# A change to a kernel

A Trainium2 kernel in raw Bass. Each change is traced through the code before it is run; then its result is given, and at the end why.

## The inputs

From the reference program:

~~~python
kernel_name = 'mk_xattn_ffn_d1_seqx_r2_272f84'
~~~

The reference program's inputs, by name, type and shape:

~~~text
x: float32 [2, 1024, 2048]
ctx_4096: float32 [2, 2048, 2048]
L0_xattn_x1_scale: float32 [1]
L0_xattn_x1_zp: float32 [1]
L0_xattn_x2_scale: float32 [1]
L0_xattn_x2_zp: float32 [1]
L0_ffn_W_base: float32 [2048, 2048]
L0_ffn_b_base: float32 [2048]
L0_ffn_W_router: float32 [8, 2048]
L0_ffn_lora_A: float32 [8, 16, 2048]
L0_ffn_lora_B: float32 [8, 2048, 16]
~~~

## The kernel

This version passes the check below. Parts that the changes do not touch are left out, as marked.

~~~python
import concourse.bass as bass
from concourse import mybir
from contextlib import ExitStack
FP32 = mybir.dt.float32
FP16 = mybir.dt.float16
I32 = mybir.dt.int32
U8 = mybir.dt.uint8
ALU = mybir.AluOpType
ACT = mybir.ActivationFunctionType
AX = mybir.AxisListType
P = 128
BATCH = 2
TOKENS = 1024
D = 2048
KT = D // P
JT = D // P
CH = 512
NC = TOKENS // CH
# ... lines 19 to 33 left out
HALF = KT // 2
PAIRS = KT // 2
STEPS = BATCH * JT
GROUPS = [[0, 1, 2]] + [[n] for n in range(3, JT)] + [[JT, JT + 1]] + [[n] for n in range(JT + 2, STEPS)]
ORDER = [(0, 0), (1, 0), (0, 1), (2, 0), (1, 1), (2, 1), (0, 2), (1, 2), (2, 2)]
ORDER += [(n, c) for g in GROUPS[1:] for c in range(NCH) for n in g]
POS = {nc_: i for i, nc_ in enumerate(ORDER)}
ROWS = BATCH * TT
EXPONENT = 0x7F800000
UNITS = JT // 2
PRODUCTS = 7
# ... lines 45 to 50 stand in the diff
QUARTERS = [(0, 0), (1, 1), (0, 1), (1, 0)]
TAKES = 7
QUARTER_AT = [0, 3, 5, 6]
FREED = [0, 1, 2, 3, 5, 6, 7]
def xattn_ffn(nc, x, xT, ctx, s1, z1, s2, z2, w_t, w_n, bias, ar, b_t, outT):
    es = ExitStack()
    with es:
# ... lines 58 to 65 left out
        def small(name, shape, dtype=FP32):
            n = 1
            for d in shape[1:]:
                n *= d
            return place(name, shape, dtype, take(name, n * (2 if dtype == FP16 else 4)))
        XB = [take(f"xb{b}", JT * 2 * TOKENS * 2) for b in range(BATCH)]
        Q = take("q", KT * QW * 2)
        C = take("c", 2 * KT * P * 4)
        CR = take("cr", NQ * KT * P * 2)
        CU = take("cu", KT * P)
        ACC = take("acc", TOKENS * 4)
        XT = take("xt", 3 * TOKENS * 4)
        x2p = [place(f"x2p{b}", [P, JT, 2, TOKENS], FP16, XB[b]) for b in range(BATCH)]
# ... lines 79 to 88 left out
        xt = [place(f"xt{s}", [P, TOKENS], FP32, XT + s * TOKENS * 4) for s in range(3)]
# ... lines 90 to 93 left out
        w_r = place("w_r", [P, D // 2], FP32, Q + 4 * KT * P * 2 + 2 * HALF * P * 4)
# ... lines 95 to 102 left out
        xd = [place(f"xd{s}", [P, TOKENS], FP32, C + s * TOKENS * 4) for s in range(2)]
# ... lines 104 to 106 left out
        meanB = place("meanB", [P, TOKENS], FP32, CR + TOKENS * 4)
        shiftB = place("shiftB", [P, TOKENS], FP32, CR + 2 * TOKENS * 4)
        HW_AT = [CU, XT]
        hwT = [[place(f"hwT{b}_{h}", [P, TOKENS], FP16, HW_AT[b] + h * TOKENS * 2) for h in range(2)] for b in range(BATCH)]
        TAIL = CU + 2 * TOKENS * 2
        b_f = [place(f"b_f{s}", [P, P], FP32, TAIL + s * P * 4) for s in range(2)]
# ... lines 113 to 126 left out
        stats = [small(f"stats{s}", [P, 4, 6]) for s in range(2)]
        mv = [small(f"mv{s}", [P, 2]) for s in range(2)]
        mean1 = small("mean1", [P, BATCH * TT])
        std1 = small("std1", [P, BATCH * TT])
        lnt = small("lnt", [P, 2, 8])
        par = small("par", [P, 25])
        asum = small("asum", [P, AR])
        nat = small("nat", [P, 2, BATCH * TT])
        nv = small("nv", [P, BATCH, 8, TT])
        bnd = small("bnd", [P, TT])
        red = small("red", [P, 4])
        spread = small("spread", [P, 2 * P])
        colt = small("colt", [P, 2])
# ... lines 140 to 146 stand in the diff
        wsum = small("wsum", [P, JT])
        lsc = small("lsc", [P, 4])
        lsc2 = small("lsc2", [P, 2, 2])
        usc = small("usc", [P, 2, 5])
        xsT = small("xsT", [P, 1])
        h_max = small("h_max", [P, 2])
        h_exp = small("h_exp", [P, 2])
        hsc = small("hsc", [P, BATCH, 2])
# ... lines 155 to 162 left out
        xs = small("xs", [P, 2, 2])
        asc = small("asc", [P, 2])
        assert at["top"] <= nc.sbuf_usable_end, (at["top"], nc.sbuf_usable_end)
# ... lines 166 to 172 stand in the diff
            return es.enter_context(nc.semaphore(name))
        par_landed = sem("par_landed")
# ... lines 175 to 177 left out
        rows_landed = [[sem(f"rows_landed{b}_{s}") for s in range(ROW_SLOTS[b])] for b in range(BATCH)]
# ... lines 179 to 194 left out
        col_added = sem("col_added")
        xt_landed = [sem(f"xt_landed{s}") for s in range(3)]
        x_stored = [sem(f"x_stored{s}") for s in range(3)]
# ... lines 198 to 219 left out
        b_step = sem("b_step")
# ... lines 221 to 225 left out
        h_turned = sem("h_turned")
        h_split = sem("h_split")
        g_step = sem("g_step")
# ... lines 229 to 238 stand in the diff
        w_out = sem("w_out")
        w_in = sem("w_in")
# ... lines 241 to 243 left out
        g_ready = sem("g_ready")
        g_taken = sem("g_taken")
        u_step = sem("u_step")
        u_ready = sem("u_ready")
        stored = [sem(f"stored{s}") for s in range(4)]
        xr_landed = [sem(f"xr_landed{s}") for s in range(4)]
        lsc_ready = sem("lsc_ready")
        lora_taken = sem("lora_taken")
        xd_landed = sem("xd_landed")
# ... lines 253 to 256 left out
        xd_stored = sem("xd_stored")
        xd_back = [sem(f"xd_back{s}") for s in range(4)]
# ... lines 259 to 278 left out
        def base_bank(m):
            return bank[(5, 7, 6, 0)[m % 4]]
# ... lines 281 to 287 left out
        def product_bank(i, p):
            return bank[PRODUCT_BANK[(PRODUCTS * i + p) % 5]]
        def w_of(i, p, part):
            s = (PRODUCTS * i + p) % W_SLOTS
            if s < HOLES:
                return x2p[1][:, 2 * s:2 * s + 2, part, CH:TOKENS]
            return w_slot[s - HOLES][:, part, :, :]
        first, second = slice(0, CH), slice(CH, TOKENS)
        X_OF = [(x2p[1], 0, first), (x2p[1], HALF, first), (x2p[0], 0, first), (x2p[0], HALF, second),
                (x2p[0], 0, second), (x2p[1], HALF, second), (x2p[0], HALF, first)]
        XD_AT = [2, 3, 4, 6]
        def x_of(p, k, part):
# ... lines 300 to 311 stand in the diff
            def load_rows(T):
                b = T // TT
# ... lines 314 to 320 left out
                sp.dma_start(ctx_f[n % 2][:, :], ctx[n // JT, n % JT, :, :, :].rearrange("p k n -> p (k n)")).then_inc(ctx_landed[n % 2], 16)
            def load_xt(n):
# ... lines 323 to 329 stand in the diff
            sp.wait_ge(par_landed, 16 * 4)
            load_rows(1)
# ... lines 332 to 345 left out
            load_ctx(3)
            load_rows(TT + 1)
# ... lines 348 to 365 stand in the diff
                sp.dma_start(w_r[:, :], w_n[j * P:(j + 1) * P, s * (D // 2):(s + 1) * (D // 2)]).then_inc(wr_landed, 16)
            def load_wf(j):
                for s in range(2):
                    if j:
                        sp.wait_ge(w_lo, 2 * j - 1 + s)
                    sp.dma_start(w_f[s][:, :, :], w_t[j, :, s * HALF:(s + 1) * HALF, :]).then_inc(wf_landed[s], 16)
            def load_b(j):
                if j >= 2:
                    sp.wait_ge(b_step, 4 * j - 4)
                sp.dma_start(b_f[j % 2][:, :], b_t[:, j * P:(j + 1) * P]).then_inc(b_landed[j % 2], 16)
# ... lines 376 to 392 stand in the diff
                sp.dma_start(outT[j * P:(j + 1) * P, b * TOKENS + c * CH:b * TOKENS + (c + 1) * CH], u[m % 4][:, :]).then_inc(stored[m % 4], 16)
            def load_xd(k):
                if k:
                    sp.wait_ge(xd_lo, 2 * k)
                else:
                    sp.wait_ge(h_turned, 2 * NC)
                    sp.wait_ge(h_spread, 2)
# ... lines 400 to 406 stand in the diff
                    sp.dma_start(xd_kept[k + UNITS * s, :, :, :], xd_p[s][:, :, :]).then_inc(xd_stored, 16)
            def load_wq(i, s):
                if i == 0:
                    sp.wait_ge(xd_stored, 32 * UNITS)
                elif s == 0:
                    sp.wait_ge(s_lo, PRODUCTS * (i - 1) + 5)
                elif s == 1:
                    sp.wait_ge(s_lo, PRODUCTS * (i - 1) + 6)
                elif s == 2:
                    sp.wait_ge(wq_sum, 4 * i)
                else:
                    sp.wait_ge(s_lo, PRODUCTS * i)
                sp.dma_start(w_q[s][:, :, :].rearrange("p h c -> p (h c)"),
                             w_t[i + UNITS * (s // 2), :, (s % 2) * HALF:(s % 2 + 1) * HALF, :].rearrange("p k o -> p (k o)")
                             ).then_inc(wq_landed[s], 16)
            def load_b2(i):
                if i:
                    sp.wait_ge(b2_step, 4 * i)
                else:
                    sp.wait_ge(b_step, 4 * JT)
                for s in range(2):
                    j = i + UNITS * s
                    sp.dma_start(b_f[s][:, :], b_t[:, j * P:(j + 1) * P]).then_inc(b2_landed[s], 16)
            sp.wait_ge(y_ready, len(ORDER))
            load_wr(0, 0)
            load_wf(0)
            load_wr(0, 1)
            sp.wait_ge(stat_ready, BATCH)
            load_b(0)
            load_b(1)
            load_wr(1, 0)
# ... lines 438 to 490 stand in the diff
                    load_x(m + 4)
                    load_b2(i + 1)
                if i + 2 < UNITS:
                    load_wq(i + 2, 0)
                store(m + 1)
                if i + 1 < UNITS:
                    load_x(m + 5)
                if i + 2 < UNITS:
                    load_wq(i + 2, 2)
                    load_wq(i + 2, 1)
                    load_wq(i + 2, 3)
# ... lines 502 to 505 left out
            for s in range(4):
                sp.wait_ge(stored[s], 16 * (OUTS // 4))
        @block.scalar
        def _(act):
            A = nc.scalar
            for i, src in enumerate((s1, z1, s2, z2)):
                act.dma_start(par[:, i:i + 1], src.rearrange("(a b) -> a b", a=1).to_broadcast([P, 1])).then_inc(par_landed, 16)
            act.wait_ge(ones_set, 1)
            A.activation(colt[:, 0:1], onesF[:, :], ACT.Sqrt)
            def ln_std_of(T):
                act.wait_ge(ln_var, T + 1)
                A.activation(std1[:, T:T + 1], lnt[:, T % 2, 0:1], ACT.Sqrt).then_inc(ln_std, 1)
# ... lines 518 to 531 left out
            def ctx_bytes_of(n):
# ... lines 533 to 535 left out
                A.activation(ctx_u[:, :], ctx_f[n % 2][:, :], ACT.Identity, bias=Z2, scale=IS2).then_inc(ctx_bytes, 1)
            def col_add_of(n):
                act.wait_ge(col_ready, n + 1)
                act.wait_ge(y_taken, POS[n, NCH - 1] + 1)
                A.activation(xt[n % 3][:, :], xt[n % 3][:, :], ACT.Identity, bias=colt[:, n % 2:n % 2 + 1]).then_inc(col_added, 1)
            def hi_of(n):
                b, j = n // JT, n % JT
                act.wait_ge(col_added, n + 1)
# ... lines 544 to 549 stand in the diff
                A.activation(pair[2][:, :], xt[n % 3][:, :], ACT.Square).then_inc(sq_done, 1)
            ln_std_of(0)
# ... lines 552 to 568 left out
            for n in range(STEPS):
# ... lines 570 to 575 left out
                if n + 4 < STEPS:
# ... lines 577 to 580 left out
                    ln_copy(T)
                if n == JT + 7:
# ... lines 583 to 592 stand in the diff
                    act.wait_ge(g_ready, NC * (j - 1))
                for s in range(2):
                    act.wait_ge(wf_landed[s], 16 * (j + 1))
                    A.activation(w_p[j % 2][0][:, s * HALF:(s + 1) * HALF, :], w_f[s][:, :, :], ACT.Copy,
                                 scale=wsc[:, j, 0, 0:1]).then_inc(w_hi, 1)
            def lora_of(m):
                act.wait_ge(g_ready, m + 1)
                if m >= 2:
                    act.wait_ge(u_ready, m - 1)
                b, j, c = out_at(m)
# ... lines 603 to 609 left out
                A.activation(sq[m % 2][:, :], lora_bank(m)[:, :], ACT.Copy, scale=by).then_inc(lora_taken, 1)
            def xd_high(k):
                act.wait_ge(xd_ready, k + 1)
                if k:
                    act.wait_ge(xd_stored, 32 * k)
                for s in range(2):
                    A.activation(xd_p[s][:, 0, :], xd[s][:, :], ACT.Copy, scale=xsT[:, 0:1]).then_inc(xd_hi, 1)
            def s_high(i, k):
                p, s, by = MADE[k]
                g = PRODUCTS * i + p
                act.wait_ge(us_ready, i + 1)
                if k in SUMS:
                    act.wait_ge(wq_sum, 4 * i + SUMS.index(k) + 1)
                else:
                    act.wait_ge(wq_landed[s], 16 * (i + 1))
                if g >= W_SLOTS:
# ... lines 626 to 632 stand in the diff
            def p1_copy(i):
                act.wait_ge(product, PRODUCTS * i + 1)
                if i:
                    act.wait_ge(c_taken, TAKES * i - 5)
                A.activation(p1c[:, :], product_bank(i, 0)[:, :], ACT.Copy).then_inc(p1_copied, 1)
            w_sums(0)
            w_high(0)
            for b in range(BATCH):
                act.wait_ge(nat_step, 4 * b + 3)
                A.activation(nv[:, b, 2, :], nv[:, b, 1, :], ACT.Sqrt).then_inc(nat_std, 1)
                act.wait_ge(route_step, 14 * b + 10)
                A.activation(ex[:, :, :], logit[:, :, :], ACT.Exp).then_inc(route_exp, 1)
                act.wait_ge(nat_turned, b + 1)
# ... lines 646 to 670 stand in the diff
                if more:
                    s_high(i + 1, 0)
                    s_high(i + 1, 1)
                p1_copy(i)
                lora_of(m)
                if more:
                    s_high(i + 1, 2)
                    s_high(i + 1, 3)
                    s_high(i + 1, 4)
                lora_of(m + 1)
                if more:
                    s_high(i + 1, 5)
# ... lines 683 to 687 left out
        def _(dve):
            V = nc.vector
            def ln_stats_of(T):
# ... lines 691 to 703 left out
                V.tensor_scalar(lnt[:, s, 0:1], mv[s][:, 1:2], EPS, None, ALU.add).then_inc(ln_var, 1)
            def ln_scale_of(T):
# ... lines 706 to 711 left out
                V.tensor_scalar(lnt[:, s, 3:4], lnt[:, s, 2:3], -0.5, 1.5, ALU.mult, ALU.add).then_inc(ln_newton, 1)
# ... lines 713 to 716 left out
                V.scalar_tensor_tensor(lnt[:, s, 5:6], mv[s][:, 0:1], lnt[:, s, 6:7], Z1, ALU.mult, ALU.add).then_inc(ln_scale, 1)
            def bound(b):
# ... lines 719 to 722 left out
                V.scalar_tensor_tensor(bnd[:, :], std1[:, b * TT:(b + 1) * TT], SQRT_D, bnd[:, :], ALU.mult, ALU.add).then_inc(bound_step, 1)
                dve.wait_ge(bound_step, v + 2)
                V.tensor_reduce(red[:, 0:1], bnd[:, :], AX.X, ALU.max).then_inc(bound_step, 1)
                dve.wait_ge(bound_step, v + 3)
                V.tensor_scalar(red[:, 1:2], red[:, 0:1], YB, 1e-30, ALU.add, ALU.max).then_inc(bound_step, 1)
                dve.wait_ge(bound_step, v + 4)
                V.tensor_copy(spread[:, 0:P], red[:, 1:2].to_broadcast([P, P])).then_inc(bound_wide, 1)
            def xscale(b):
                dve.wait_ge(bound_turned, b + 1)
                V.tensor_reduce(red[:, 2:3], bound_bank(b), AX.X, ALU.max).then_inc(bound_step, 1)
# ... lines 733 to 736 left out
                V.tensor_scalar(xs[:, b, 1:2], red[:, 2:3], 2.0 ** -14, None, ALU.mult).then_inc(nat_prev, 1)
                dve.wait_ge(nat_prev, b + 1)
                V.tensor_scalar(xs[:, b, 0:1], red[:, 3:4], 2.0 ** 14, None, ALU.mult).then_inc(xscale_ready, 1)
            def ctx_ready_of(n):
# ... lines 741 to 743 left out
                V.tensor_scalar(ctx_q[n % NQ][:, :, :].rearrange("p k n -> p (k n)"), ctx_u[:, :], LO2, None, ALU.add).then_inc(ctx_ready, 1)
# ... lines 745 to 824 left out
            def ar_bound():
# ... lines 826 to 828 left out
                V.tensor_reduce(red[:, 0:1], ar_f[:, :, :], AX.XY, ALU.max, apply_absolute_value=True).then_inc(ar_max, 1)
# ... lines 830 to 832 left out
                V.tensor_copy(spread[:, 0:P], red[:, 1:2].to_broadcast([P, P])).then_inc(bound_wide, 1)
            def ar_scale():
                dve.wait_ge(bound_turned, 3)
                V.tensor_reduce(red[:, 2:3], bound_bank(2), AX.X, ALU.max).then_inc(ar_max, 1)
# ... lines 837 to 864 left out
            for n in range(3, STEPS):
# ... lines 866 to 897 left out
                    ar_scale()
                if n == JT + 8:
# ... lines 900 to 923 stand in the diff
                V.tensor_scalar(wsc[:, j, 0, :], w_exp[:, 1, :], 2.0 ** 14, None, ALU.mult).then_inc(w_scaled, 1)
                dve.wait_ge(w_scaled, j + 1)
                if j >= 2:
                    dve.wait_ge(g_ready, NC * (j - 1))
                V.tensor_scalar(b_p[j % 2][0][:, :], b_f[j % 2][:, :], wsc[:, j, 0, 1:2], None, ALU.mult).then_inc(b_step, 1)
                dve.wait_ge(b_step, 4 * j + 3)
                V.scalar_tensor_tensor(b_p[j % 2][1][:, :], b_f[j % 2][:, :], wsc[:, j, 0, 1:2], b_p[j % 2][0][:, :],
                                       ALU.mult, ALU.subtract).then_inc(b_step, 1)
            def lora_scale_of(j):
                V.tensor_tensor(lsc[:, j % 4:j % 4 + 1], wsc[:, j, 1, 1:2], hsc[:, 0, 1:2], ALU.mult).then_inc(lsc_ready, 1)
            def w_low(j):
                for s in range(2):
                    dve.wait_ge(w_hi, 2 * j + s + 1)
                    V.scalar_tensor_tensor(w_p[j % 2][1][:, s * HALF:(s + 1) * HALF, :].rearrange("p k o -> p (k o)"),
# ... lines 938 to 945 stand in the diff
            V.tensor_copy(asum[:, :], bank[7][:, 64:64 + AR])
            V.tensor_copy(nat[:, :, :].rearrange("p a g -> p (a g)"), bank[7][:, 0:2 * BATCH * TT]).then_inc(nat_prev, 1)
# ... lines 948 to 950 left out
            def natural(b):
                g = slice(b * TT, (b + 1) * TT)
                v = 4 * b - 1
                dve.wait_ge(h_ready, (b + 1) * TT)
                for q, n in enumerate(H_BANKS[b]):
# ... lines 956 to 959 left out
                V.tensor_scalar(nv[:, b, VE, :], nat[:, 1, g], 1.0 / D, EPS, ALU.mult, ALU.add).then_inc(nat_step, 1)
# ... lines 961 to 972 left out
                V.tensor_scalar(nv[:, b, MR, :], nv[:, b, MR, :], -0.5, 1.5, ALU.mult, ALU.add).then_inc(route_step, 1)
# ... lines 974 to 980 left out
                V.tensor_scalar(tile1[:, 0, :], nv[:, b, RS, :], xs[:, b, 1:2], asc[:, 1:2], ALU.mult, ALU.mult).then_inc(route_step, 1)
                dve.wait_ge(route_step, w + 5)
                V.memset(red[:, 2:3], 0.0).then_inc(nat_ready, 1)
            def route(b):
                w = 14 * b
                for t in range(TT):
                    h = h_tile(b, t)
                    if t == 0 and b > 0:
                        dve.wait_ge(h_turned, NC * b)
# ... lines 990 to 995 left out
                V.tensor_tensor(logit[:, :, :], logit[:, :, :],
                                tile1[:, 0, :].unsqueeze(2).to_broadcast([P, TT, E]), ALU.mult).then_inc(route_step, 1)
# ... lines 998 to 1002 left out
                V.tensor_reduce(tile1[:, 1, :], logit[:, :, :], AX.X, ALU.max).then_inc(route_step, 1)
                dve.wait_ge(route_step, w + 8)
                V.tensor_tensor(eq[:, :, :, :], eq[:, :, :, :], lower[:, :, :].unsqueeze(1).to_broadcast([P, TT, E, E]), ALU.mult).then_inc(route_step, 1)
                dve.wait_ge(route_step, w + 9)
                V.tensor_tensor(gt[:, :, :, :], gt[:, :, :, :], eq[:, :, :, :], ALU.add)
                V.tensor_tensor(logit[:, :, :], logit[:, :, :],
                                tile1[:, 1, :].unsqueeze(2).to_broadcast([P, TT, E]), ALU.subtract).then_inc(route_step, 1)
# ... lines 1010 to 1017 left out
                V.tensor_reduce(tile1[:, 0, :], ex[:, :, :], AX.X, ALU.add).then_inc(route_step, 1)
# ... lines 1019 to 1023 left out
                V.tensor_tensor(ex[:, :, :], ex[:, :, :], tile1[:, 1, :].unsqueeze(2).to_broadcast([P, TT, E]), ALU.mult).then_inc(hw_step, 1)
# ... lines 1025 to 1028 left out
            def h_bound_of(b):
                dve.wait_ge(hw_ready, b + 1)
                V.tensor_reduce(h_max[:, 0:1], cent[:, :, :, :].rearrange("p t e r -> p (t e r)"), AX.X, ALU.max,
                                apply_absolute_value=True).then_inc(h_step, 1)
# ... lines 1033 to 1035 left out
                V.tensor_copy(h_wide[:, :], h_max[:, 1:2].to_broadcast([P, P])).then_inc(h_bound, 1)
            def h_scale_of(b):
                dve.wait_ge(h_spread, b + 1)
                V.tensor_reduce(h_exp[:, 0:1], h_bound_bank(b), AX.X, ALU.max).then_inc(h_step, 1)
# ... lines 1040 to 1042 left out
                V.reciprocal(h_exp[:, 1:2], h_exp[:, 0:1])
                V.tensor_scalar(hsc[:, b, 1:2], h_exp[:, 0:1], 2.0 ** -14, None, ALU.mult).then_inc(h_step, 1)
                dve.wait_ge(h_step, 6 * b + 5)
                V.tensor_scalar(hsc[:, b, 0:1], h_exp[:, 1:2], 2.0 ** 14, None, ALU.mult).then_inc(h_step, 1)
                dve.wait_ge(h_step, 6 * b + 6)
            def h_split_of(b):
                for c in range(NC):
                    t = slice(c * CH, (c + 1) * CH)
                    n = NC * b + c
                    dve.wait_ge(h_turned, n + 1)
                    V.tensor_scalar(hwT[b][0][:, t], h_turned_bank(b, c)[:, :], hsc[:, b, 0:1], None, ALU.mult).then_inc(h_split, 1)
                    dve.wait_ge(h_split, 2 * n + 1)
                    V.scalar_tensor_tensor(hwT[b][1][:, t], h_turned_bank(b, c)[:, :], hsc[:, b, 0:1], hwT[b][0][:, t],
                                           ALU.mult, ALU.subtract).then_inc(h_split, 1)
# ... lines 1057 to 1067 stand in the diff
            h_bound_of(1)
            w_scale_of(1)
            lora_scale_of(1)
            w_low(1)
            h_scale_of(1)
            h_split_of(1)
            V.tensor_scalar(xsT[:, 0:1], xs[:, 1, 0:1], 0.25, None, ALU.mult)
            def out_of(m, src, by):
# ... lines 1076 to 1096 stand in the diff
                dve.wait_ge(xd_step, 3 * k + 1)
                V.tensor_tensor(xd[0][:, CH:TOKENS], xd[0][:, CH:TOKENS], xd[0][:, 0:CH], ALU.subtract).then_inc(xd_step, 1)
                dve.wait_ge(xd_step, 3 * k + 2)
                V.tensor_tensor(xd[0][:, 0:CH], xd[1][:, CH:TOKENS], xd[0][:, 0:CH], ALU.add).then_inc(xd_step, 1)
                dve.wait_ge(xd_step, 3 * k + 3)
                V.tensor_tensor(xd[1][:, 0:CH], xd[1][:, 0:CH], xd[0][:, 0:CH], ALU.subtract).then_inc(xd_ready, 1)
            def xd_low(k):
                for s in range(2):
                    dve.wait_ge(xd_hi, 2 * k + s + 1)
                    V.scalar_tensor_tensor(xd_p[s][:, 1, :], xd[s][:, :], xsT[:, 0:1], xd_p[s][:, 0, :], ALU.mult, ALU.subtract).then_inc(xd_lo, 1)
            def unit_scale(i):
                r = usc[:, i % 2, :]
                if i >= 2:
                    dve.wait_ge(s_hi, PRODUCTS * (i - 1))
                V.tensor_tensor(r[:, 0:1], wsc[:, i, 1, 0:1], wsc[:, i + UNITS, 1, 0:1], ALU.max)
                V.tensor_tensor(r[:, 1:2], wsc[:, i, 0, 0:1], wsc[:, i + UNITS, 0, 0:1], ALU.min).then_inc(us_step, 1)
                dve.wait_ge(us_step, i + 1)
                V.tensor_scalar(r[:, 4:5], r[:, 0:1], 8.0, None, ALU.mult)
                V.tensor_scalar(r[:, 2:3], r[:, 1:2], 0.125, None, ALU.mult)
                V.tensor_scalar(r[:, 3:4], r[:, 1:2], 0.5, None, ALU.mult).then_inc(us_ready, 1)
            def quarter_sum(i, k):
# ... lines 1118 to 1123 left out
                if at:
                    dve.wait_ge(s_lo, PRODUCTS * i + k)
# ... lines 1126 to 1134 left out
            def s_low(i, k):
                p, s, by = MADE[k]
                dve.wait_ge(s_hi, PRODUCTS * i + k + 1)
                V.scalar_tensor_tensor(w_of(i, p, 1), w_q[s][:, :, :], usc[:, i % 2, (3 if by == 4 else 2):(4 if by == 4 else 3)],
                                       w_of(i, p, 0), ALU.mult, ALU.subtract).then_inc(s_lo, 1)
            def make(i, k):
                if k in SUMS:
                    quarter_sum(i, k)
                s_low(i, k)
            def b2_of(i):
                dve.wait_ge(g_ready, PLAIN + 4 * i)
                for s in range(2):
                    j = i + UNITS * s
                    dve.wait_ge(b2_landed[s], 16 * (i + 1))
                    V.tensor_scalar(b_p[s][0][:, :], b_f[s][:, :], wsc[:, j, 0, 1:2], None, ALU.mult).then_inc(b2_step, 1)
                    dve.wait_ge(b2_step, 4 * i + 2 * s + 1)
                    V.scalar_tensor_tensor(b_p[s][1][:, :], b_f[s][:, :], wsc[:, j, 0, 1:2], b_p[s][0][:, :], ALU.mult, ALU.subtract).then_inc(b2_step, 1)
                    ins = V.tensor_tensor(lsc2[:, i % 2, s:s + 1], wsc[:, j, 1, 1:2], hsc[:, 1, 1:2], ALU.mult)
                ins.then_inc(lsc2_ready, 1)
            def take(i, k):
                dst, one, p = ((ct, p1c, 1), (u2, p1c, 2), (u3, u2, 3), (ct, u3, 4), (u2, u2, 4), (ct, u2, 5), (ct, u3, 6))[k]
                dve.wait_ge(product, PRODUCTS * i + p + 1)
# ... lines 1157 to 1160 left out
                if k in QUARTER_AT:
                    dve.wait_ge(g_taken, PLAIN + 4 * i + QUARTER_AT.index(k))
                V.tensor_tensor(dst[:, :], one[:, :], product_bank(i, p)[:, :], ALU.add).then_inc(c_taken, 1)
            def quarter_out(i, q):
                take(i, QUARTER_AT[q])
                dve.wait_ge(c_taken, TAKES * i + QUARTER_AT[q] + 1)
# ... lines 1167 to 1197 stand in the diff
            for i in range(UNITS):
                more = i + 1 < UNITS
                if more:
                    unit_scale(i + 1)
                if i:
                    quarter_out(i - 1, 3)
                else:
                    plain_out(PLAIN - 1)
                if more:
                    make(i + 1, 0)
                    make(i + 1, 1)
# ... lines 1209 to 1226 left out
        def _(pool):
# ... lines 1228 to 1236 left out
            def roundtrip(src, done, value, row, out_sem, in_sem, count):
# ... lines 1238 to 1241 left out
                pool.dma_start(spread[:, 0:a * P], scratch[row:row + a, :].rearrange("r p -> (r p)").rearrange("(o q) -> o q", o=1).to_broadcast([P, a * P])).then_inc(in_sem, 16)
# ... lines 1243 to 1245 left out
        def _(pe):
            M = nc.tensor
            pe.wait_ge(par_step, 3)
            def turn(T):
# ... lines 1250 to 1253 left out
                dst = bank[6].bitcast(FP16)
# ... lines 1255 to 1351 left out
            def h_products(b):
                for t in range(TT):
# ... lines 1354 to 1361 left out
                    if b == 0 and t == 3:
                        pe.wait_ge(y_taken, len(ORDER))
                        pe.wait_ge(col_ready, STEPS)
                    for q, (xh, ah) in enumerate(((0, 0), (1, 0), (0, 1))):
                        for k in range(KT):
                            ins = M.matmul(h_tile(b, t), x2p[b][:, k, xh, t * P:(t + 1) * P], ar_p[ah][:, k, :],
# ... lines 1368 to 1370 left out
            pe.wait_ge(lo_done, STEPS)
            h_products(1)
            def lora(m, s, b, t):
                for q, (bh, hh) in enumerate(((0, 0), (0, 1), (1, 0))):
                    ins = M.matmul(lora_bank(m)[:, :], b_p[s][bh][:, :], hwT[b][hh][:, t], start=(q == 0), stop=(q == 2))
                ins.then_inc(g_ready, 1)
# ... lines 1377 to 1383 stand in the diff
                    turn_nat(1)
                if m == 2:
                    turn_h(1)
                    turn_h_bound(1)
                if m == 3:
                    pe.wait_ge(nat_copied, 2)
                    pe.wait_ge(h_split, 2 * NC + 1)
                if m >= 4:
                    pe.wait_ge(g_taken, m - 3)
                for k in range(KT):
                    for q, (wh, xh) in enumerate(((0, 0), (0, 1), (1, 0))):
                        M.matmul(base_bank(m)[:, :], w_p[j % 2][wh][:, k, :], x2p[0][:, k, xh, t], start=(k == 0 and q == 0), stop=(k == KT - 1 and q == 2))
                if m == 0:
                    pe.wait_ge(h_split, 2 * NC)
# ... lines 1398 to 1402 left out
            def multiply(i, p):
                pe.wait_ge(s_lo, PRODUCTS * i + MADE_AT[p] + 1)
                if i == 0 and p in XD_AT:
                    pe.wait_ge(xd_back[XD_AT.index(p)], 32)
                g = PRODUCTS * i + p
                if g in (2, 3, 4):
                    pe.wait_ge(g_taken, PLAIN + g - 5)
                elif g >= 5 and p == 5:
                    pe.wait_ge(p1_copied, i + 1)
                elif g >= 5:
                    pe.wait_ge(c_taken, TAKES * (i if p == 6 else i - 1) + FREED[(p + 2) % PRODUCTS])
# ... lines 1414 to 1418 left out
            def quarter_lora(i, q):
# ... lines 1420 to 1425 left out
                elif m == PLAIN + 2:
                    pe.wait_ge(g_taken, PLAIN)
# ... lines 1428 to 1475 left out
~~~

## The check

Each version is built for the chip and then run in the instruction-level simulator with its race detector on. The run must end, and the outputs must be finite and agree with the reference within bounds. A version can fail by a data race, a semaphore race, a deadlock, NaN or inf, wrong values, a read of memory that it has not written, or a refusal by the build. The simulator fills memory that was never written with NaN and refuses most reads of bytes that still belong to an earlier tile.

## Change 1, to the kernel above

~~~diff
--- before.py
+++ after.py
@@ -45,6 +45,8 @@
 HOLES = 4
 W_SLOTS = 10
 PLAIN = NC * JT
+DIFF_AT = [2, 3, 5, 6, 8, 9, 11, 12]
+FIRST_MADE = {13: (0, 1), 14: (2, 3, 4), 15: (5, 6)}
 MADE = [(0, 0, 1), (1, 1, 1), (4, 2, 4), (2, 2, 4), (3, 0, 4), (5, 1, 1), (6, 3, 4)]
 SUMS = (2, 3, 4, 5)
 MADE_AT = {p: k for k, (p, _, _) in enumerate(MADE)}
@@ -140,7 +142,7 @@
         lower = small("lower", [P, E, E])
         tile1 = small("tile1", [P, 2, TT])
         bias_s = small("bias_s", [P, JT])
-        wst = small("wst", [P, 2, 8])
+        wst = small("wst", [P, 2, 2, 4])
         w_max = small("w_max", [P, 2])
         w_exp = small("w_exp", [P, 2, 2])
         wsc = small("wsc", [P, JT, 2, 2])
@@ -166,7 +168,7 @@
         pair = [es.enter_context(nc.psum_tensor(f"pair{i}", [P, 2 * CH], FP32)) for i in range(4)]
         bank = [pair[i // 2][:, (i % 2) * CH:(i % 2 + 1) * CH] for i in range(8)]
         scratch = nc.dram_tensor("scratch", [8, P], FP32, kind="Internal").ap()
-        x_kept = nc.dram_tensor("x_kept", [STEPS, P, TOKENS], FP32, kind="Internal").ap()
+        x_kept = nc.dram_tensor("x_kept", [JT, P, TOKENS], FP32, kind="Internal").ap()
         xd_kept = nc.dram_tensor("xd_kept", [JT, P, 2, TOKENS], FP16, kind="Internal").ap()
         nat_rows = nc.dram_tensor("nat_rows", [BATCH, 3, TOKENS], FP32, kind="Internal").ap()
         def sem(name):
@@ -229,10 +231,11 @@
         nat_turned = sem("nat_turned")
         nat_copied = sem("nat_copied")
         nat_out = sem("nat_out")
-        spread_landed = [sem(f"spread_landed{b}") for b in range(BATCH)]
+        spread_landed = [sem(f"spread_landed{b}") for b in range(BATCH + 1)]
         wr_landed = sem("wr_landed")
         wf_landed = [sem(f"wf_landed{s}") for s in range(2)]
         b_landed = [sem(f"b_landed{s}") for s in range(2)]
+        w_copied = sem("w_copied")
         w_summed = sem("w_summed")
         w_step = sem("w_step")
         w_bound = sem("w_bound")
@@ -300,12 +303,16 @@
             t, k0, half = X_OF[p]
             return t[:, k0 + k, part, half]
         def out_at(m):
+            if m < PLAIN - 4:
+                return 0, m // NC, m % NC
             if m < PLAIN:
-                return 0, m // NC, m % NC
+                return 0, JT - 2 + m % 2, (m - PLAIN + 4) // 2
             i, q = (m - PLAIN) // 4, (m - PLAIN) % 4
             h, c = QUARTERS[q]
             return 1, i + UNITS * h, c
         OUTS = PLAIN + 4 * UNITS
+        def kept(n):
+            return len([m for m in range(JT, n + 1) if m % 3 == n % 3])
         block = es.enter_context(nc.Block())
         @block.sync
         def _(sp):
@@ -323,7 +330,8 @@
                 if n >= 3:
                     sp.wait_ge(sq_done, n - 2)
                     sp.wait_ge(lo_done, n - 2)
-                    sp.wait_ge(x_stored[n % 3], 16 * (n // 3))
+                    if n - 3 >= JT:
+                        sp.wait_ge(x_stored[n % 3], 16 * kept(n - 3))
                 b, j = n // JT, n % JT
                 sp.dma_start(xt[n % 3][:, :], xT[j * P:(j + 1) * P, b * TOKENS:(b + 1) * TOKENS]).then_inc(xt_landed[n % 3], 16)
             load_rows(0)
@@ -348,18 +356,12 @@
             load_ctx(4)
             load_ctx(5)
             sp.dma_start(ar_f[:, :, :], ar).then_inc(ar_landed, 16)
-            def keep_x(n):
-                sp.wait_ge(col_added, n + 1)
-                sp.dma_start(x_kept[n, :, :], xt[n % 3][:, :]).then_inc(x_stored[n % 3], 16)
             for n in range(3, STEPS):
-                keep_x(n - 3)
                 load_xt(n)
                 if n + 3 < STEPS:
                     load_ctx(n + 3)
                 if n % 2 and (n + 1) // 2 < TT:
                     load_rows(TT + (n + 1) // 2)
-            for n in range(STEPS - 3, STEPS):
-                keep_x(n)
             def load_wr(j, s):
                 if 2 * j + s:
                     sp.wait_ge(w_summed, 2 * j + s)
@@ -376,17 +378,17 @@
             def rows_out(b):
                 sp.wait_ge(nat_copied, b + 1)
                 sp.dma_start(nat_rows[b].rearrange("m (t p) -> (m t) p", p=P), natT[:, b, :]).then_inc(nat_out, 16)
-            def rows_in(b):
+            def rows_in(b, c):
                 sp.wait_ge(nat_out, 16 * (b + 1))
                 if b:
-                    sp.wait_ge(u_ready, PLAIN)
+                    sp.wait_ge(u_ready, PLAIN - 2 + 2 * c)
+                t = slice(c * CH, (c + 1) * CH) if b else slice(0, TOKENS)
                 for m, dst in enumerate((rstdB, meanB, shiftB)):
-                    sp.dma_start(dst[:, :], nat_rows[b, m:m + 1, :].to_broadcast([P, TOKENS])).then_inc(spread_landed[b], 16)
+                    sp.dma_start(dst[:, t], nat_rows[b, m:m + 1, t].to_broadcast([P, t.stop - t.start])).then_inc(spread_landed[b + c], 16)
             def load_x(m):
                 b, j, c = out_at(m)
-                if m >= 4:
-                    sp.wait_ge(stored[m % 4], 16 * (m // 4))
-                sp.dma_start(u[m % 4][:, :], x_kept[b * JT + j, :, c * CH:(c + 1) * CH]).then_inc(xr_landed[m % 4], 16)
+                sp.wait_ge(stored[m % 4], 16 * (m // 4))
+                sp.dma_start(u[m % 4][:, :], x_kept[j, :, c * CH:(c + 1) * CH]).then_inc(xr_landed[m % 4], 16)
             def store(m):
                 b, j, c = out_at(m)
                 sp.wait_ge(u_ready, m + 1)
@@ -400,7 +402,7 @@
                     sp.wait_ge(nat_out, 32)
                     sp.wait_ge(hw_ready, 2)
                 for s in range(2):
-                    sp.dma_start(xd[s][:, :], x_kept[JT + k + UNITS * s, :, :]).then_inc(xd_landed, 16)
+                    sp.dma_start(xd[s][:, :], x_kept[k + UNITS * s, :, :]).then_inc(xd_landed, 16)
             def store_xd(k):
                 sp.wait_ge(xd_lo, 2 * k + 2)
                 for s in range(2):
@@ -438,53 +440,49 @@
             load_wf(1)
             load_wr(1, 1)
             for s in range(3):
-                sp.wait_ge(x_stored[s], 16 * ((STEPS - 1 - s) // 3 + 1))
+                sp.wait_ge(x_stored[s], 16 * len([n for n in range(JT, STEPS) if n % 3 == s]))
             sp.wait_ge(lo_done, STEPS)
             sp.wait_ge(acc_done, STEPS)
-            for m in range(2):
-                load_x(m)
             rows_out(0)
-            rows_in(0)
-            for m in range(2, 4):
-                load_x(m)
+            rows_in(0, 0)
             rows_out(1)
             load_b(2)
             load_wr(2, 0)
             load_wf(2)
             load_wr(2, 1)
+            load_wr(3, 0)
+            load_wr(3, 1)
             store(0)
             for j in range(1, JT):
                 if j + 2 < JT:
                     load_b(j + 2)
-                    load_wr(j + 2, 0)
                     load_wf(j + 2)
-                if 2 <= j < 2 + UNITS:
-                    load_xd(j - 2)
-                if j + 2 < JT:
-                    load_wr(j + 2, 1)
+                if j + 3 < JT:
+                    load_wr(j + 3, 0)
+                if j in DIFF_AT:
+                    load_xd(DIFF_AT.index(j))
+                if j == JT - 3:
+                    for s in range(4):
+                        load_wq(0, s)
+                if j + 3 < JT:
+                    load_wr(j + 3, 1)
                 store(2 * j - 1)
-                load_x(2 * j + 2)
-                load_x(2 * j + 3)
-                if 2 <= j < 2 + UNITS:
-                    store_xd(j - 2)
-                if j == 3 + UNITS:
-                    for s in (0, 1, 2, 3):
-                        load_wq(0, s)
+                if j == JT - 1:
+                    rows_in(1, 0)
+                    load_x(PLAIN)
+                    load_x(PLAIN + 1)
+                    load_b2(0)
+                if j in DIFF_AT:
+                    store_xd(DIFF_AT.index(j))
                 store(2 * j)
-                if j == JT - 1:
-                    load_b2(0)
             for s in (0, 2, 1, 3):
                 load_wq(1, s)
-            for s, (k0, half) in enumerate(((0, first), (HALF, second), (0, second), (HALF, first))):
-                sp.wait_ge(g_ready, PLAIN - 1 if half == first else PLAIN)
-                for h in range(2):
-                    sp.dma_start(x2p[0][:, k0:k0 + HALF, h, half],
-                                 xd_kept[k0:k0 + HALF, :, h, half].rearrange("j p t -> p j t")).then_inc(xd_back[s], 16)
             load_x(PLAIN + 2)
-            rows_in(1)
             for i in range(UNITS):
                 m = PLAIN + 4 * i
                 store(m - 1)
+                if i == 0:
+                    rows_in(1, 1)
                 load_x(m + 3)
                 store(m)
                 if i + 1 < UNITS:
@@ -544,6 +542,8 @@
                 if j == 0:
                     act.wait_ge(xscale_ready, b + 1)
                 A.activation(x2p[b][:, j, 0, :], xt[n % 3][:, :], ACT.Copy, scale=xs[:, b, 0:1]).then_inc(hi_done, 1)
+                if b:
+                    act.dma_start(x_kept[j, :, :], xt[n % 3][:, :]).then_inc(x_stored[n % 3], 16)
             def sq_of(n):
                 if n >= 1:
                     act.wait_ge(acc_done, n)
@@ -583,10 +583,13 @@
                     act.wait_ge(ar_scaled, 1)
                     A.activation(ar_p[0][:, :, 0:AR], ar_f[:, :, :], ACT.Copy, scale=asc[:, 0:1]).then_inc(ar_hi, 1)
             def w_sums(j):
+                if j >= 2:
+                    act.wait_ge(w_bound, j - 1)
                 for s in range(2):
                     act.wait_ge(wr_landed, 16 * (2 * j + s + 1))
-                    act.wait_ge(w_step, 4 * j + 1 + s)
-                    A.activation(w_r[:, :], w_r[:, :], ACT.Copy, accum_out=wst[:, s, 1:2]).then_inc(w_summed, 1)
+                    A.activation(w_r[:, :], w_r[:, :], ACT.Copy, accum_out=wst[:, j % 2, s, 1:2]).then_inc(w_copied, 1)
+                    act.wait_ge(w_copied, 2 * j + s + 1)
+                    A.activation(w_r[:, :], w_r[:, :], ACT.Abs, accum_out=wst[:, j % 2, s, 0:1]).then_inc(w_summed, 1)
             def w_high(j):
                 act.wait_ge(w_scaled, j + 1)
                 if j >= 2:
@@ -626,7 +629,7 @@
                     act.wait_ge(product, g - W_SLOTS + 1)
                 elif g >= HOLES:
                     act.wait_ge(w_lo, 2 * JT)
-                    act.wait_ge(g_ready, (0, 0, 0, PLAIN - 2, PLAIN - 2, PLAIN)[g - HOLES])
+                    act.wait_ge(g_ready, (0, 0, 0, PLAIN - 1, PLAIN - 1, PLAIN)[g - HOLES])
                 else:
                     act.wait_ge(h_ready, BATCH * TT)
                 A.activation(w_of(i, p, 0), w_q[s][:, :, :], ACT.Copy, scale=usc[:, i % 2, (3 if by == 4 else 2):(4 if by == 4 else 3)]).then_inc(s_hi, 1)
@@ -646,25 +649,35 @@
                 A.activation(natT[:, b, :], nat_bank(b)[0:3 * TT, 0:P], ACT.Copy).then_inc(nat_copied, 1)
                 if b == 0:
                     w_sums(1)
+            def xd_load(s):
+                k0, half, m = ((0, first, PLAIN - 2), (HALF, second, PLAIN), (0, second, PLAIN), (HALF, first, PLAIN - 2))[s]
+                act.wait_ge(g_ready, m)
+                act.wait_ge(u_step, 3 * m)
+                for h in range(2):
+                    act.dma_start(x2p[0][:, k0:k0 + HALF, h, half],
+                                  xd_kept[k0:k0 + HALF, :, h, half].rearrange("j p t -> p j t")).then_inc(xd_back[s], 16)
             w_high(1)
+            w_sums(2)
             lora_of(0)
-            w_sums(2)
+            w_sums(3)
             for j in range(1, JT):
                 if j + 1 < JT:
                     w_high(j + 1)
                 lora_of(2 * j - 1)
-                if j + 2 < JT:
-                    w_sums(j + 2)
-                if 2 <= j < 2 + UNITS:
-                    xd_high(j - 2)
-                if j == JT - 2:
-                    for k in range(4):
-                        s_high(0, k)
                 if j == JT - 1:
-                    for k in range(4, PRODUCTS):
-                        s_high(0, k)
+                    act.wait_ge(xd_stored, 32 * UNITS)
+                    xd_load(0)
+                    xd_load(3)
+                if j + 3 < JT:
+                    w_sums(j + 3)
+                if j in DIFF_AT:
+                    xd_high(DIFF_AT.index(j))
+                for k in FIRST_MADE.get(j, ()):
+                    s_high(0, k)
                 lora_of(2 * j)
             lora_of(PLAIN - 1)
+            xd_load(1)
+            xd_load(2)
             for i in range(UNITS):
                 m = PLAIN + 4 * i
                 more = i + 1 < UNITS
@@ -900,24 +913,21 @@
                     ar_low()
             lo_of(STEPS - 1)
             acc_of(STEPS - 1)
-            def w_max_of(j, s):
-                dve.wait_ge(wr_landed, 16 * (2 * j + s + 1))
-                V.tensor_reduce(wst[:, s, 0:1], w_r[:, :], AX.X, ALU.max, apply_absolute_value=True).then_inc(w_step, 1)
             def w_bound_of(j):
+                w = wst[:, j % 2, :, :]
                 dve.wait_ge(b_landed[j % 2], 16 * (j // 2 + 1))
-                V.tensor_reduce(wst[:, 0, 2:3], b_f[j % 2][:, :], AX.X, ALU.max, apply_absolute_value=True).then_inc(b_step, 1)
-                dve.wait_ge(w_step, 4 * j + 2)
+                V.tensor_reduce(w[:, 0, 2:3], b_f[j % 2][:, :], AX.X, ALU.max, apply_absolute_value=True).then_inc(b_step, 1)
+                dve.wait_ge(w_summed, 2 * j + 2)
                 dve.wait_ge(b_step, 4 * j + 1)
-                V.tensor_scalar(w_max[:, 0:1], wst[:, 0, 0:1], wst[:, 1, 0:1], 1e-30, ALU.max, ALU.max)
-                V.tensor_scalar(w_max[:, 1:2], wst[:, 0, 2:3], 1e-30, None, ALU.max).then_inc(w_bound, 1)
-                dve.wait_ge(w_summed, 2 * j + 2)
-                V.tensor_scalar(wsum[:, j:j + 1], wst[:, 0, 1:2], wst[:, 1, 1:2], -1.0, ALU.add, ALU.mult)
+                V.tensor_scalar(wsum[:, j:j + 1], w[:, 0, 1:2], w[:, 1, 1:2], -1.0, ALU.add, ALU.mult)
+                V.tensor_scalar(w_max[:, 0:1], w[:, 0, 0:1], w[:, 1, 0:1], 1e-30, ALU.add, ALU.max)
+                V.tensor_scalar(w_max[:, 1:2], w[:, 0, 2:3], 1e-30, None, ALU.max).then_inc(w_bound, 1)
             def w_scale_of(j):
                 dve.wait_ge(w_in, 16 * (j + 1))
                 V.tensor_reduce(w_exp[:, 0, :], spread[:, :].rearrange("p (q a) -> p a q", a=2), AX.X, ALU.max).then_inc(w_step, 1)
-                dve.wait_ge(w_step, 4 * j + 3)
+                dve.wait_ge(w_step, 2 * j + 1)
                 V.tensor_scalar(w_exp[:, 0, :].bitcast(I32), w_exp[:, 0, :].bitcast(I32), EXPONENT, None, ALU.bitwise_and).then_inc(w_step, 1)
-                dve.wait_ge(w_step, 4 * j + 4)
+                dve.wait_ge(w_step, 2 * j + 2)
                 V.reciprocal(w_exp[:, 1, :], w_exp[:, 0, :])
                 V.tensor_scalar(wsc[:, j, 1, :], w_exp[:, 0, :], 2.0 ** -14, None, ALU.mult).then_inc(b_step, 1)
                 dve.wait_ge(b_step, 4 * j + 2)
@@ -938,8 +948,6 @@
                                            w_f[s][:, :, :].rearrange("p k o -> p (k o)"), wsc[:, j, 0, 0:1],
                                            w_p[j % 2][0][:, s * HALF:(s + 1) * HALF, :].rearrange("p k o -> p (k o)"),
                                            ALU.mult, ALU.subtract).then_inc(w_lo, 1)
-            w_max_of(0, 0)
-            w_max_of(0, 1)
             w_bound_of(0)
             dve.wait_ge(asum_ready, 1)
             dve.wait_ge(stat_ready, BATCH)
@@ -1057,11 +1065,9 @@
             natural(0)
             route(0)
             h_bound_of(0)
-            w_max_of(1, 0)
             h_scale_of(0)
             lora_scale_of(0)
             h_split_of(0)
-            w_max_of(1, 1)
             w_bound_of(1)
             natural(1)
             route(1)
@@ -1076,21 +1082,33 @@
                 b, j, c = out_at(m)
                 t = slice(c * CH, (c + 1) * CH)
                 o, s = u[m % 4], sq[m % 2]
-                dve.wait_ge(xr_landed[m % 4], 16 * (m // 4 + 1))
-                if m in (0, PLAIN):
-                    dve.wait_ge(spread_landed[b], 16 * 3)
-                V.scalar_tensor_tensor(o[:, :], meanB[:, t], wsum[:, j:j + 1], o[:, :], ALU.mult, ALU.add).then_inc(u_step, 1)
-                dve.wait_ge(u_step, 2 * m + 1)
-                V.tensor_tensor(o[:, :], o[:, :], shiftB[:, t], ALU.add).then_inc(u_step, 1)
+                if m in (0, PLAIN, PLAIN + 1):
+                    dve.wait_ge(spread_landed[m - PLAIN + 1 if m else 0], 16 * 3)
+                if b == 0:
+                    if m >= 4:
+                        dve.wait_ge(stored[m % 4], 16 * (m // 4))
+                    v = 3 * m
+                    V.scalar_tensor_tensor(o[:, :], meanB[:, t], wsum[:, j:j + 1], shiftB[:, t], ALU.mult, ALU.add).then_inc(u_step, 1)
+                    dve.wait_ge(u_step, v + 1)
+                    V.scalar_tensor_tensor(o[:, :], x2p[0][:, j, 1, t], xs[:, 0, 1:2], o[:, :], ALU.mult, ALU.add).then_inc(u_step, 1)
+                    dve.wait_ge(u_step, v + 2)
+                    V.scalar_tensor_tensor(o[:, :], x2p[0][:, j, 0, t], xs[:, 0, 1:2], o[:, :], ALU.mult, ALU.add).then_inc(u_step, 1)
+                else:
+                    dve.wait_ge(xr_landed[m % 4], 16 * ((m - PLAIN) // 4 + 1))
+                    v = 3 * PLAIN + 2 * (m - PLAIN)
+                    V.scalar_tensor_tensor(o[:, :], meanB[:, t], wsum[:, j:j + 1], o[:, :], ALU.mult, ALU.add).then_inc(u_step, 1)
+                    dve.wait_ge(u_step, v + 1)
+                    V.tensor_tensor(o[:, :], o[:, :], shiftB[:, t], ALU.add).then_inc(u_step, 1)
                 dve.wait_ge(lora_taken, m + 1)
                 V.scalar_tensor_tensor(s[:, :], src[:, :], by, s[:, :], ALU.mult, ALU.add).then_inc(g_taken, 1)
                 dve.wait_ge(g_taken, m + 1)
                 V.tensor_tensor(s[:, :], s[:, :], rstdB[:, t], ALU.mult).then_inc(g_step, 1)
                 dve.wait_ge(g_step, m + 1)
-                dve.wait_ge(u_step, 2 * m + 2)
+                dve.wait_ge(u_step, v + (2 if b else 3))
                 V.scalar_tensor_tensor(o[:, :], s[:, :], bias_s[:, j:j + 1], o[:, :], ALU.add, ALU.add).then_inc(u_ready, 1)
             def plain_out(m):
-                out_of(m, base_bank(m), wsc[:, m // NC, 1, 0:1])
+                j = out_at(m)[1]
+                out_of(m, base_bank(m), wsc[:, j, 1, 0:1])
             def xd_of(k):
                 dve.wait_ge(xd_landed, 32 * (k + 1))
                 V.tensor_tensor(xd[1][:, CH:TOKENS], xd[1][:, CH:TOKENS], xd[0][:, CH:TOKENS], ALU.subtract).then_inc(xd_step, 1)
@@ -1167,31 +1185,23 @@
                 if q == 1:
                     take(i, 4)
                 out_of(PLAIN + 4 * i + q, ct, usc[:, i % 2, 4:5])
-            w_max_of(2, 0)
+            w_bound_of(2)
             plain_out(0)
-            w_max_of(2, 1)
-            w_bound_of(2)
             for j in range(1, JT):
                 if j + 1 < JT:
                     w_scale_of(j + 1)
                     lora_scale_of(j + 1)
                     w_low(j + 1)
                 if j + 2 < JT:
-                    w_max_of(j + 2, 0)
+                    w_bound_of(j + 2)
                 plain_out(2 * j - 1)
-                if 2 <= j < 2 + UNITS:
-                    xd_of(j - 2)
-                if j + 2 < JT:
-                    w_max_of(j + 2, 1)
-                    w_bound_of(j + 2)
-                if 2 <= j < 2 + UNITS:
-                    xd_low(j - 2)
-                if j == JT - 2:
-                    unit_scale(0)
-                    for k in range(4):
-                        make(0, k)
-                if j == JT - 1:
-                    for k in range(4, PRODUCTS):
+                if j in DIFF_AT:
+                    xd_of(DIFF_AT.index(j))
+                    xd_low(DIFF_AT.index(j))
+                if j in FIRST_MADE:
+                    if j == JT - 3:
+                        unit_scale(0)
+                    for k in FIRST_MADE[j]:
                         make(0, k)
                 plain_out(2 * j)
             b2_of(0)
@@ -1377,7 +1387,7 @@
             def plain_tile(m):
                 b, j, c = out_at(m)
                 t = slice(c * CH, (c + 1) * CH)
-                if c == 0:
+                if c == 0 and m < PLAIN:
                     pe.wait_ge(w_lo, 2 * j + 2)
                     pe.wait_ge(b_step, 4 * j + 4)
                 if m == 1:
~~~

### Trace

1. Hunks in order.
- New tables `DIFF_AT` (8 values, UNITS is 8) and `FIRST_MADE`.
- `wst` becomes [P,2,2,4], the same 64 bytes. `x_kept` shrinks to JT rows.
- `spread_landed` gains a third semaphore; `w_copied` is new.
- `out_at` reorders tiles 28..31; `kept` is new. `load_xt` waits on `x_stored` only past JT.
- `keep_x` leaves SP; an ACT dma_start in `hi_of` replaces it for b=1.
- `rows_in` is split by column half. `load_x` serves batch 1 only. `load_wr` runs one tile earlier.
- The `xd_back` loads move to ACT as `xd_load`.
- `w_sums` takes over the weight bound with ACT.Abs; `w_max_of` goes.
- `out_of` rebuilds the batch-0 residual from `x2p[0]`; `u_step` counts 3 per plain tile.
- One s_high `g_ready` constant and the PE `c == 0` guard change.

2. Tile order. For m=28..31, `JT - 2 + m % 2, (m - PLAIN + 4) // 2` gives (14,0), (15,0), (14,1), (15,1), so all four tiles are covered once. PE waits `w_lo, 2*j+2` at c==0: m=28 asks 30 and m=29 asks 32, both produced by w_low(14) and w_low(15). w_high(15) waits g_ready 28, so tile 13 is finished. `plain_out` now takes j from `out_at`, so wsc follows. The lora call and the lsc choice are in lines left out.

3. Weight slots. Does tile 14's stationary operand get overwritten too soon? Its last tile is now m=30, done at g_ready 31; the tuple reads `PLAIN - 1, PLAIN - 1, PLAIN`, i.e. 31, 31, 32. That matches a lengthening by one tile.

4. Weight bound. For j=0, Copy goes to w_r with accum in wst[:,0,s,1], w_copied 1; ACT waits 1; Abs in place puts its sum in wst[:,0,s,0], w_summed 1. The in-place read after write is closed by `act.wait_ge(w_copied, 2 * j + s + 1)`. load_wr waits w_summed 2j+s, so w_r has one load in flight. w_bound_of waits w_summed 2j+2 before reading. Slot reuse: w_sums(2) waits w_bound 1, raised by w_bound_of(0)'s last DVE read; w_sums(15) waits 14, raised by w_bound_of(13).

5. Is a sum of absolutes a legal bound? It is at least the maximum, so nothing overflows. Scaled weights become smaller, but at 2^14 over the bound typical values remain about 10 for evenly spread rows, and the fp16 low part stays accurate to about 2^-20 absolute. Precision remains ample. Per the Trainium skill's ScalarE page, abs is filler in every table set, so no missing-entry result arises.

6. w_step now counts 2 per j: `2*j+1`, `2*j+2`, both raised in w_scale_of. b_step order is bound(2), scale(2), bound(3), scale(3), as before: bound(j+2) raises 4(j+2)+1 after scale(j+1) reached 4(j+1)+4. No printed wait on the old w_step numbers remains.

7. Start-up deadlock check. SP: load_wr(2,1) waits w_summed 5, load_wr(3,0) waits 6, load_wr(3,1) waits 7, then store(0). ACT: w_high(1), w_sums(2) (w_bound 1), lora_of(0), w_sums(3) (w_bound 2). DVE: w_bound_of(2) needs w_summed 6, then plain_out(0). Nothing here waits for store(0).
Middle trip j=5: load_wr(8,0) waits w_summed 16 from w_sums(7), in ACT trip 4; load_wf(7) waits w_lo 13 and 14 from w_low(6), the start of DVE trip 5; w_sums(8) waits w_bound 7 from w_bound_of(6) in DVE trip 4. xd_low(2) waits xd_hi, which ACT issues after w_sums(8), whose second half SP loads right after load_xd. No cycle.

8. Last trips. At j=13 SP issues load_wq(0,*) after xd_stored 256; store_xd(7) was issued at j=12. s_high(0,0) and (0,1) write x2p[1] holes after h_ready. At j=14, k=2 has g=4 and needs w_lo 32, which w_low(15) raises at the head of DVE trip 14, before plain_out(27) and make. At j=15, plain_out(29) precedes make 5 and 6.

9. Residual from x2p[0]. hi is xt*xs and lo the remainder, both taken after col_added; times `xs[:, 0, 1:2]`, the inverse, they restore x. The former x_kept copy was also after col_added. fp32 and fp16 SBUF operands are mixed, and both fit a scalar_tensor_tensor.

10. Overwriting x2p[0]. First halves (s=0 and s=3) wait g_ready 30 and u_step 90. Tiles 0..29 raise 3 each, so 90 means tile 29's last read is done; tiles 30 and 31 read only the second half. Second halves wait 32 and 96. Each xd_back gets 2×16, the 32 PE expects, and the index order matches XD_AT. The u_step of tile 29 needs no lora_taken, so ACT does not block itself.

11. Rows. rows_in(1,0) waits u_ready 30 and rewrites columns 0..511, while tiles 30 and 31 read 512..1023. rows_in(1,1) waits 32. m=32 (c=0) waits spread_landed[1]=48; m=33 (c=1) waits spread_landed[2]=48. rows_in(1,1) follows store(31), whose u_ready 32 comes from plain_out(31) on DVE, ahead of both.

12. u slots. DVE waits stored[m%4] 16*(m//4) before writing; load_x(33) waits 128, and store(29) is already issued. xr_landed counts start at PLAIN, `(m - PLAIN)//4 + 1`. First writes to u at m=0 follow spread_landed[0], which SP issues after its lo_done, acc_done and x_stored waits.

13. ACT stores of xt. hi_of waits col_added before the dma_start, so the source is complete. load_xt(19) waits x_stored[1] at 16*kept(16)=16; load_xt(31) waits 16*kept(28)=16*5 (16,19,22,25,28). Batch-0 slots need none, since nothing is stored. SP's closing totals are 6,5,5 for slots 0,1,2 (18..30; 16..28; 17..29 gives five, and 31 makes slot 1 six).

14. That last count is corrected: slot 0 holds 18,21,24,27,30 (5), slot 1 holds 16..31 (6), slot 2 holds 17..29 (5). The code computes them by list, so waits equal increments.

15. Does hwT[1], which lies on xt[0] (`HW_AT = [CU, XT]`), overwrite tile 30 before its ACT-queue read ends? SP waits x_stored, but the printed chain from there reaches DVE only at w_bound_of(2) or spread_landed, after h_split_of(1). In the earlier kernel the same store was issued by SP with the same waits behind it, and later SP loads reach DVE. turn_h, turn_nat and the route tail, where an order might stand, are left out. In time the store is long finished. This stays open rather than closed.

16. Weighing. Counts, reordered tiles, slot reuse and deadlock chains agree. The riskiest new access that is closed is xd_load over x2p[0], closed by `act.wait_ge(u_step, 3 * m)` with g_ready. The remaining doubt is the data race of step 15, possible and not shown. The forecast is a pass, with a data race as the likeliest alternative.

Verdict before the run: it passes the check (chance of passing: 66 in 100).

### Result

The version failed with a data race.

~~~text
RaceCondition: Single-core race (core 0)
WRITE(hwT1_0_111) without proper synchronization with prior op READ(xt0_77) that updates x_stored0 to 80, but this WRITE only waited on x_stored0 >= 64. The prior op is SDMA packets on HWDGE queue of Activation (qActDynamicHW) engines 0,1,2,3,4,5,6,7,8,9,10,11,12,13,14,15 (#18 on engine 0).
Prior Instruction I-1324 : ACT DMACopy out=[dt.float32@x_kept_set+1835008:[[1024, 128], [1, 1024]]] in=[dt.float32@xt0_77_set:[[1024, 128], [1, 1024]]] queue=qActDynamicHW mode=Copy oob_is_err=True cce_op=AluOpType.bypass single_packet=False ant_dge_precooked=True  update:S[x_stored0]+=16
Current Instruction I-3455 : DVE TensorScalarPtr wait:S[h_turned]>=3 out=[dt.float16@hwT1_0_111_set:[[1024, 128], [1, 512]]] in=[dt.float32@pair1_set:[[1024, 128], [1, 512]], dt.float32@hsc_168_set+2:[[4, 128], [1, 1]]] op0=AluOpType.mult reverse0=False op1=AluOpType.bypass reverse1=False apply_transpose=False is_tensor_scalar_addr=False is_scalar_tensor_tensor=False is_tensor_tensor_scan=False negate_second_output=False  update:S[h_split]++1
~~~

## Trying a fix

Step 15 found it: I-1324 is tile 30's store, the fifth on slot 0 (80); DVE's write to hwT[1][0] knows only load_xt(30)'s 64. DVE must wait for all three slots' totals before its tail, since left-out tiles may also lie over XT.

~~~diff
--- before.py
+++ after.py
@@ -914,4 +914,6 @@
             lo_of(STEPS - 1)
             acc_of(STEPS - 1)
+            for n in range(STEPS - 3, STEPS):
+                dve.wait_ge(x_stored[n % 3], 16 * kept(n))
             def w_bound_of(j):
                 w = wst[:, j % 2, :, :]
~~~

kept(29), kept(30) and kept(31) are 5, 5 and 6, so DVE waits 80 on slots 2 and 0 and 96 on slot 1. Those are final totals, and ACT issues the stores in hi_of without needing DVE's tail, so no cycle appears. Both halves of hwT[1], and writes that follow DVE's later signals, come after the reads. A second fault may have been hidden in the later tiles or left-out lines; a pass is likelier. Chance of passing: 77 in 100.

The patched version passed the check.

The pass confirms that full store totals ahead of DVE's tail close the race; it was not run on a chip. The patch cures it with more order than the message needs: "DVE must wait for all three slots' totals" is too strong, since only slot 0 lies under `hwT[1]`. Slots 1 and 2 rest on a guess at left-out lines. It also makes `w_bound_of(0)` wait for the last stores. By the printed lines, slot 0's wait alone could stand in `h_split_of(1)`, ahead of the first write; that version was not run.

## Why change 1 failed

The rule, from the Trainium skill's DMA page, is that only the full completion count shows a DMA is finished.

Before the change, likely ring order protected the row: `keep_x` went out on SP's queue, and DVE, from `w_max_of(0, 0)` on, waited for weight loads issued later there. Within one ring a later packet's write comes after an earlier packet's read, and the store and the weight load each span 128 partitions, so both spread over the same 16 rings of SP's queue. ACT's queue has other rings.

A chip has no order here either and could store overwritten rows; how often was not measured.

The trace in hindsight. Step 15 named the exact pair, then set it aside with "In time the store is long finished" and "the same store was issued by SP with the same waits behind it". Elapsed time orders nothing, and the second claim leaves out the change of queue. The deleted `w_max_of` calls are not the loss: `w_bound_of(1)` still waits for `load_wr(1, 1)` through `w_summed`, but that load says nothing about a store on another ring.

Listing DVE's waits before the write would have shown none for the fifth store on slot 0: the step itself found that the printed chain arrives only afterwards. Step 16 then ranked an unclosed race below a pass.

Step 13's totals of 6, 5, 5 were wrong, and step 14 rightly made them 5, 6, 5.

To carry over. When a DMA moves to another engine's queue, a wait on a later DMA of the old queue no longer covers it by ring order, only if the old queue's engine waited for its full completion count before issuing that later DMA: check every writer that reuses the DMA's source bytes for a path from that DMA's full completion count, or for ring order on the new queue, from later writes on every ring that the DMA uses.
